# A change to a kernel

A Trainium2 kernel in Tile for eight cores. Each change is traced through the code before it is run; then its result is given, and at the end why.

## The inputs

From the reference program:

~~~python
kernel_name = 'mk_decoder_preln_d1_seqx_r8_f31f26'
~~~

The reference program's inputs, by name, type and shape, before any split over the cores:

~~~text
x: bfloat16 [16, 128, 128]
ctx_512: bfloat16 [16, 128, 64]
L0_attn_A_log: bfloat16 [128, 16]
L0_attn_D_param: bfloat16 [128]
L0_attn_Wd: bfloat16 [128, 128]
L0_attn_bd: bfloat16 [128]
L0_attn_WB: bfloat16 [128, 16]
L0_attn_bB: bfloat16 [16]
L0_attn_WC: bfloat16 [128, 16]
L0_attn_bC: bfloat16 [16]
L0_attn_Wr: bfloat16 [128, 4]
L0_attn_br: bfloat16 [4]
L0_attn_up_w: bfloat16 [4, 128, 512]
L0_attn_up_b: bfloat16 [4, 512]
L0_attn_down_w: bfloat16 [4, 512, 128]
L0_attn_down_b: bfloat16 [4, 128]
L0_attn_ln_w: bfloat16 [128]
L0_attn_ln_b: bfloat16 [128]
L0_xattn_Wq: bfloat16 [128, 128]
L0_xattn_bq: bfloat16 [128]
L0_xattn_Wk: bfloat16 [64, 128]
L0_xattn_bk: bfloat16 [128]
L0_xattn_Wv: bfloat16 [64, 128]
L0_xattn_bv: bfloat16 [128]
L0_ffn_wg: bfloat16 [128, 8]
L0_ffn_fc1_w: bfloat16 [8, 512, 128]
L0_ffn_fc1_b: bfloat16 [8, 512]
L0_ffn_fc2_w: bfloat16 [8, 512, 128]
L0_ffn_fc2_b: bfloat16 [8, 128]
L0_ffn_ln_gamma: bfloat16 [128]
L0_ffn_ln_beta: bfloat16 [128]
~~~

## The kernel

This version passes the check below. Lines that stand in the diff are not repeated here, as marked.

~~~python
import ml_dtypes
import numpy as np
from concourse import dve_ops, mybir
from concourse.kernels.custom_comms.mesh import tile_mesh_allgather_device
import concourse.bass as bass
F32 = mybir.dt.float32
BF = mybir.dt.bfloat16
F16 = mybir.dt.float16
I32 = mybir.dt.int32
U32 = mybir.dt.uint32
A = mybir.AluOpType
AF = mybir.ActivationFunctionType
X = mybir.AxisListType.X
CORES = ("core_a", "core_b", "hbm")
# ... lines 15 to 20 stand in the diff
def kernel(tc, ins, outs):
    nc = tc.nc
    v, act, pool, pe, sp = nc.vector, nc.scalar, nc.gpsimd, nc.tensor, nc.sync
    def P(name):
# ... lines 25 to 31 stand in the diff
    for r in range(8):
        before[r, :, :r] = 1.0
    before_d = nc.inline_tensor(before, "before")
    iota_d = nc.inline_tensor(np.tile(np.arange(8, dtype=np.float32), (128, 1)), "iota8")
# ... lines 36 to 43 stand in the diff
            n_big[0] += 1
            return pbig.tile(shape, dt, tag="big", name=f"big{n_big[0]}")
        def small(shape, dt=F32):
            n_big[0] += 1
            return psm.tile(shape, dt, tag="sm", name=f"sm{n_big[0]}")
        def load(name, shape, ap, eng, dt=BF):
# ... lines 50 to 219 stand in the diff
                    v.tensor_tensor(out=h[b][:, :, t : t + 1], in0=aa[b][:, :, t : t + 1], in1=h[b][:, :, t - 1 : t], op=A.mult)
                    v.tensor_tensor(out=h[b][:, :, t : t + 1], in0=h[b][:, :, t : t + 1], in1=bt[b][:, :, t : t + 1], op=A.add)
                    src = h[b]
                else:
# ... lines 224 to 235 stand in the diff
                pe.transpose(tp[:64, b, :], ctx[:, b, :], kbf[:])
            pe.transpose(tp[:, 2, :], wq[:], kbf[:])
            ctxT = w.tile([64, NB, 128], BF, name="ctxT")
            wqT = w.tile([128, 128], BF, name="wqT")
            act.copy(ctxT[:], tp[:64, 0:NB, :])
            act.copy(wqT[:], tp[:, 2, :])
            kp = small([128, NB, 128])
            pe.matmul(kp[:].rearrange("p b k -> p (b k)"), wkk[:], ctxT[:].rearrange("p b k -> p (b k)"), start=True, stop=True)
            kT = w.tile([128, NB, 128], F16, name="kT")
            bk32 = w.tile([D, 1], F32, name="bk32")
            pool.tensor_copy(bk32[:], bkc[:])
            act.activation(kT[:], kp[:], AF.Identity, bias=bk32[:])
            mp = small([128, NB, 128])
            pe.matmul(mp[:].rearrange("p b k -> p (b k)"), wqT[:], kT[:].rearrange("p b k -> p (b k)"), start=True, stop=True)
# ... lines 250 to 298 stand in the diff
            act.activation(hid[:], p[:], AF.Silu)
# ... lines 300 to 308 stand in the diff
            v.max_index(ix[:], m8[:], lg[b][:])
            ixf = wk.tile([T, 1], F32, name="ixf")
            v.tensor_copy(ixf[:], ix[:, 0:1])
            nd = wk.tile([T, E1], F32, name="nd")
            v.tensor_scalar(out=nd[:], in0=lg[b][:, 0:E1], scalar1=m8[:, 0:1], scalar2=None, op0=A.subtract)
            pr = wk.tile([T, E1], F32, name="pr")
            pool.tensor_tensor(out=pr[:], in0=econst[:, 0:E1], in1=nd[:], op=A.pow)
            sm = wk.tile([T, 1], F32, name="smx")
            v.reduce_sum(out=sm[:], in_=pr[:], axis=X)
# ... lines 318 to 326 stand in the diff
            acc = ss
            for e in range(E1):
                nacc = wk.tile([T, D], F32, name=f"acc{e % 2}")
                v.scalar_tensor_tensor(out=nacc[:], in0=yo[:, e, :], scalar=g[:, e : e + 1], in1=acc[:], op0=A.mult, op1=A.add)
                acc = nacc
            mv = mean_var("ln1", acc[:])
            rs = rstd_pool("ln1", mv)
            t = wk.tile([T, D], F32, name="lt")
            v.scalar_tensor_tensor(out=t[:], in0=acc[:], scalar=mv[:, 0:1], in1=lnw[:], op0=A.subtract, op1=A.mult)
            x1 = wk.tile([T, D], F32, name="x1")
            v.scalar_tensor_tensor(out=x1[:], in0=t[:], scalar=rs[:], in1=x0b[:, b, :], op0=A.mult, op1=A.add)
            return x1
        def norm_T(name, src):
            mv = mean_var(name, src[:])
            rs = rstd_pool(name, mv)
            n = wk.tile([T, D], F16, name=f"n_{name}")
            v.tensor_scalar(out=n[:], in0=src[:], scalar1=mv[:, 0:1], scalar2=rs[:], op0=A.subtract, op1=A.mult)
            p = small([128, T], F16)
            pe.transpose(p[:], n[:], id16)
            nT = wk.tile([128, T], F16, name=f"nT_{name}")
            v.tensor_copy(nT[:], p[:])
            return n, nT
# ... lines 349 to 363 stand in the diff
            o = small([T, 132])
            pe.matmul(o[:, 0:129], pT[:], vaug[:, b, 0:129], start=True, stop=True)
            rc = wk.tile([T, 1], F32, name="rc")
            v.reciprocal(rc[:], o[:, 128:129])
            x2 = wk.tile([T, D], F32, name="x2")
            v.scalar_tensor_tensor(out=x2[:], in0=o[:, 0:128], scalar=rc[:], in1=x1[:], op0=A.mult, op1=A.add)
            return x2
        mk = w.tile([T, NB, 16], F16, name="mk")
        gt = w.tile([T, NB, 16], F32, name="gt")
        def route2(b, nT):
            lp = small([T, E2])
            pe.matmul(lp[:], nT[:], wg[:], start=True, stop=True)
            l8 = wk.tile([T, 8], F32, name="l8")
            v.tensor_copy(l8[:], lp[:])
            m8 = wk.tile([T, 8], F32, name="m82")
            ix = wk.tile([T, 8], U32, name="ix2")
            v.max(out=m8[:], in_=l8[:])
            v.max_index(ix[:], m8[:], l8[:])
            ixf = wk.tile([T, 2], F32, name="ixf2")
            v.tensor_copy(ixf[:], ix[:, 0:2])
            for k in range(2):
                v.tensor_scalar(out=mk[:, b, 8 * k : 8 * k + 8], in0=iota[:], scalar1=ixf[:, k : k + 1], scalar2=None, op0=A.is_equal)
            d = wk.tile([T, 1], F32, name="d2")
            v.tensor_tensor(out=d[:], in0=m8[:, 1:2], in1=m8[:, 0:1], op=A.subtract)
            r = wk.tile([T, 2], F32, name="r2")
            pool.tensor_tensor(out=r[:, 1:2], in0=econst[:, 0:1], in1=d[:], op=A.pow)
            g = wk.tile([T, 2], F32, name="gg2")
            v.tensor_scalar(out=g[:, 0:1], in0=r[:, 1:2], scalar1=1.0, scalar2=None, op0=A.add)
            v.reciprocal(g[:, 0:1], g[:, 0:1])
            v.tensor_tensor(out=g[:, 1:2], in0=g[:, 0:1], in1=r[:, 1:2], op=A.mult)
# ... lines 394 to 408 stand in the diff
        def capacity():
            ct = small([128, 3, 16])
            pe.matmul(ct[:, 2, :], one16, mk[:, 0, :], start=True, stop=False)
            pe.matmul(ct[:, 2, :], one16, mk[:, 1, :], start=False, stop=True)
            mine = w.tile([128, 16], F32, name="cnt_mine")
            v.tensor_copy(mine[:], ct[:, 2, :])
            pe.matmul(ct[:, 0, :], tri16, mk[:, 0, :], start=True, stop=True)
            pe.matmul(ct[:, 1, :], one16, mk[:, 0, :], start=True, stop=False)
            pe.matmul(ct[:, 1, :], tri16, mk[:, 1, :], start=False, stop=True)
            cum = w.tile([128, 2, 16], F32, name="cum")
            v.tensor_copy(cum[:], ct[:, 0:2, :])
            tile_mesh_allgather_device(tc, cnt_all[:], mine[:], "R p f -> S p R f", replica_groups=GROUPS)
            pm = w.tile([128, 8, 16], F32, name="pm")
            v.tensor_tensor(out=pm[:], in0=cnt_all[:], in1=bef[:].unsqueeze(2).to_broadcast([128, 8, 16]), op=A.mult)
            base = w.tile([128, 16], F32, name="base")
            v.reduce_sum(out=base[:], in_=pm[:].rearrange("p r j -> p j r"), axis=X)
            tot = w.tile([128, 8], F32, name="tot")
            v.reduce_sum(out=tot[:], in_=cnt_all[:, :, 0:8].rearrange("p r j -> p j r"), axis=X)
            v.tensor_tensor(out=base[:, 8:16], in0=base[:, 8:16], in1=tot[:], op=A.add)
            v.tensor_tensor(out=cum[:], in0=cum[:], in1=base[:].unsqueeze(1).to_broadcast([128, 2, 16]), op=A.add)
            v.scalar_tensor_tensor(out=cum[:], in0=cum[:], scalar=CAP + 0.5, in1=gt[:], op0=A.is_le, op1=A.mult)
            v.tensor_tensor(out=gfin[:], in0=cum[:, :, 0:8], in1=cum[:, :, 8:16], op=A.add)
# ... lines 431 to 441 stand in the diff
            v.scalar_tensor_tensor(out=t[:], in0=acc[:], scalar=mv[:, 0:1], in1=gam[:], op0=A.subtract, op1=A.mult)
            o = w.tile([T, D], BF, name=f"o{b}")
            v.scalar_tensor_tensor(out=o[:], in0=t[:], scalar=rs[:], in1=x2b[:], op0=A.mult, op1=A.add)
# ... lines 445 to 480 stand in the diff
~~~

## The check

Each version is built for the chip and then run in the instruction-level simulator with its race detector on. The run must end, and the outputs must be finite and agree with the reference within bounds. A version can fail by a data race, a semaphore race, a deadlock, NaN or inf, wrong values, a read of memory that it has not written, or a refusal by the build. The simulator fills memory that was never written with NaN and refuses most reads of bytes that still belong to an earlier tile. Tile gives a tile its slot at its first write; tiles of one tag take their slots in the order in which the code first writes them, while other ready work may be reordered; a deadlock over slots is found when the kernel is built. The race detector takes semaphore waits and drains, with what follows from them, as order. Queue order serves between TensorE's matmuls and transposes, except in the row-tile case below; on another engine it does not order a compute instruction's write after an earlier compute instruction's read, whatever the distance. It also counts as data races, when nothing orders them, two engines on one PSUM bank and 32-partition quadrant, reads included; two matmuls from different row tiles of one tiling mode into one bank and quadrant; and two Pool instructions in which different Q7 cores both read or both write the same 16 partitions, the cores being counted from each operand's start partition. A wait on an engine's compute instruction covers its earlier compute instructions. Most reads of SBUF or PSUM bytes last written under another tensor's name are refused, padding included.

## Change 1, to the kernel above

~~~diff
--- before.py
+++ after.py
@@ -15,6 +15,7 @@
 NB, T, D, S = 2, 128, 128, 16
 E1, E2, C = 4, 8, 4
 CAP = 640.0
+WARM = 14
 GROUPS = [list(range(8))]
 def input_shard_spec():
     return {"x": (CORES, None, None), "ctx_512": (CORES, None, None)}
@@ -25,7 +26,7 @@
         return ins[name].ap() if hasattr(ins[name], "ap") and callable(ins[name].ap) else ins[name][:]
     eye = np.eye(128)
     tri = np.triu(np.ones((128, 128)))
-    c16 = np.concatenate([eye, tri, np.ones((128, 128))], 1).astype(np.float16)
+    c16 = np.concatenate([eye, tri, np.ones((128, 128)), np.eye(128, 1) @ np.ones((1, 128))], 1).astype(np.float16)
     c16_d = nc.inline_tensor(c16, "c16")
     cbf_d = nc.inline_tensor(eye.astype(ml_dtypes.bfloat16), "cbf")
     before = np.zeros((8, 128, 8), np.float32)
@@ -36,8 +37,8 @@
     with (
         tc.sbuf_pool(name="w", bufs=1) as w,
         tc.sbuf_pool(name="wk", bufs=2) as wk,
-        tc.psum_pool(name="big", bufs=3) as pbig,
-        tc.psum_pool(name="sm", bufs=2) as psm,
+        tc.psum_pool(name="big", bufs=2) as pbig,
+        tc.psum_pool(name="sm", bufs=4) as psm,
     ):
         n_big = [0]
         def big(shape, dt=F32):
@@ -50,170 +51,187 @@
             t = w.tile(shape, dt, name=name)
             eng.dma_start(out=t[:], in_=ap)
             return t
+        def padded(name, shape):
+            t = w.tile(shape, BF, name=name)
+            pool.memset(t[:], 0.0)
+            return t
         def bc(ap, n=128):
             return ap[:].unsqueeze(0).to_broadcast([n, ap.shape[0]])
-        x_tok = load("x_tok", [T, NB, D], P("x").rearrange("b t d -> t b d"), sp)
-        k16 = load("k16", [128, 384], c16_d[:, :], act, F16)
+        warm = w.tile([128, 512], F16, name="warm")
+        v.memset(warm[:], 0.0)
+        eps5 = w.tile([128, 1], F32, name="eps5")
+        v.memset(eps5[:], 1e-5)
+        nc.scalar.preload_act_table_set("natural_log_exp_and_others")
+        x_tok = w.tile([T, NB, D], BF, name="x_tok")
+        for b in range(NB):
+            sp.dma_start(out=x_tok[:, b, :], in_=P("x")[b])
+        k16 = load("k16", [128, 512], c16_d[:, :], act, F16)
+        alog = load("alog", [D, S], P("L0_attn_A_log")[:, :], act)
+        wbc = padded("wbc", [D, 128])
+        bbc = padded("bbc", [128, 1])
         wd = load("wd", [D, D], P("L0_attn_Wd")[:, :], sp)
-        wb = load("wb", [D, S], P("L0_attn_WB")[:, :], act)
-        wc = load("wc", [D, S], P("L0_attn_WC")[:, :], sp)
-        alog = load("alog", [D, S], P("L0_attn_A_log")[:, :], act)
-        bd = load("bd", [D, 1], P("L0_attn_bd").unsqueeze(1), sp)
-        bBr = load("bBr", [1, S], P("L0_attn_bB").unsqueeze(0), sp)
-        bCr = load("bCr", [1, S], P("L0_attn_bC").unsqueeze(0), sp)
+        sp.dma_start(out=wbc[:, 0:S], in_=P("L0_attn_WB")[:, :])
+        act.dma_start(out=wbc[:, S : 2 * S], in_=P("L0_attn_WC")[:, :])
+        bd = load("bd", [D, 1], P("L0_attn_bd").unsqueeze(1), act)
+        sp.dma_start(out=bbc[0:S, :], in_=P("L0_attn_bB").unsqueeze(1))
+        sp.dma_start(out=bbc[S : 2 * S, :], in_=P("L0_attn_bC").unsqueeze(1))
         dcol = load("dcol", [D, 1], P("L0_attn_D_param").unsqueeze(1), sp)
         dbc = load("dbc", [128, D], bc(P("L0_attn_D_param")), sp)
         kbf = load("kbf", [128, 128], cbf_d[:, :], sp)
+        upb = padded("upb", [128, 128])
+        sp.dma_start(out=upb[:, 0:16].rearrange("p (e c) -> p e c", c=C), in_=P("L0_attn_up_b").rearrange("e (p c) -> p e c", c=C))
+        wr = load("wr", [D, E1], P("L0_attn_Wr")[:, :], sp)
+        brb = load("brb", [128, E1], bc(P("L0_attn_br")), sp)
+        up = load("up", [D, E1, 512], P("L0_attn_up_w").rearrange("e d f -> d e f"), sp)
+        dn = load("dn", [128, E1, C, D], P("L0_attn_down_w").rearrange("e (p c) d -> p e c d", c=C), sp)
+        dnb = padded("dnb", [128, E1, D])
+        sp.dma_start(out=dnb[0:1, :, :], in_=P("L0_attn_down_b").unsqueeze(0))
         ctx = load("ctx", [128, NB, 64], P("ctx_512").rearrange("b k d -> k b d"), sp)
         wq = load("wq", [D, D], P("L0_xattn_Wq")[:, :], sp)
         wkk = load("wkk", [64, D], P("L0_xattn_Wk")[:, :], sp)
         wv = load("wv", [64, D], P("L0_xattn_Wv")[:, :], sp)
         bqc = load("bqc", [D, 1], P("L0_xattn_bq").unsqueeze(1), sp)
         bkc = load("bkc", [D, 1], P("L0_xattn_bk").unsqueeze(1), sp)
-        bvr = load("bvr", [1, D], P("L0_xattn_bv").unsqueeze(0), sp)
-        wr = load("wr", [D, E1], P("L0_attn_Wr")[:, :], sp)
-        brr = load("brr", [1, E1], P("L0_attn_br").unsqueeze(0), sp)
-        upb = load("upb", [128, E1, C], P("L0_attn_up_b").rearrange("e (p c) -> p e c", c=C), sp)
-        up = load("up", [D, E1, 512], P("L0_attn_up_w").rearrange("e d f -> d e f"), sp)
-        dn = load("dn", [128, E1, C, D], P("L0_attn_down_w").rearrange("e (p c) d -> p e c d", c=C), sp)
-        dnb = load("dnb", [1, E1, D], P("L0_attn_down_b").unsqueeze(0), sp)
+        bvr = padded("bvr", [128, D])
+        sp.dma_start(out=bvr[0:1, :], in_=P("L0_xattn_bv").unsqueeze(0))
         lnw = load("lnw", [128, D], bc(P("L0_attn_ln_w")), sp)
         lnb = load("lnb", [128, D], bc(P("L0_attn_ln_b")), sp)
         fc1 = load("fc1", [128, E2, C, D], P("L0_ffn_fc1_w").rearrange("e (p c) d -> p e c d", c=C), sp)
-        f1b = load("f1b", [128, E2, C], P("L0_ffn_fc1_b").rearrange("e (p c) -> p e c", c=C), sp)
+        f1b = padded("f1b", [128, 128])
+        sp.dma_start(out=f1b[:, 0:32].rearrange("p (e c) -> p e c", c=C), in_=P("L0_ffn_fc1_b").rearrange("e (p c) -> p e c", c=C))
         fc2 = load("fc2", [128, E2, C, D], P("L0_ffn_fc2_w").rearrange("e (p c) d -> p e c d", c=C), sp)
-        f2b = load("f2b", [1, E2, D], P("L0_ffn_fc2_b").unsqueeze(0), sp)
+        f2b = padded("f2b", [128, E2, D])
+        sp.dma_start(out=f2b[0:1, :, :], in_=P("L0_ffn_fc2_b").unsqueeze(0))
         wg = load("wg", [D, E2], P("L0_ffn_wg")[:, :], sp)
         gam = load("gam", [128, D], bc(P("L0_ffn_ln_gamma")), sp)
         bet = load("bet", [128, D], bc(P("L0_ffn_ln_beta")), sp)
         iota = load("iota", [128, 8], iota_d[:, :], sp, F32)
-        pid = pool.partition_id()
-        bef = w.tile([128, 8], F32, name="bef")
-        pool.dma_start(out=bef[:], in_=before_d[bass.ds(pid, 1), :, :].rearrange("o p r -> (o p) r"))
-        id16, tri16, one16 = k16[:, 0:128], k16[:, 128:256], k16[:, 256:384]
-        onerow = one16[0:1, :]
-        eye32 = w.tile([128, 128], F32, name="eye32")
-        pool.tensor_copy(eye32[:], id16)
-        wr32 = w.tile([128, E1], F32, name="wr32")
-        pool.tensor_copy(wr32[:], wr[:])
-        br32 = w.tile([1, E1], F32, name="br32")
-        pool.tensor_copy(br32[:], brr[:])
-        one32 = w.tile([1, 128], F32, name="one32")
-        pool.memset(one32[:], 1.0)
-        eps5 = w.tile([128, 1], F32, name="eps5")
-        pool.memset(eps5[:], 1e-5)
-        nhalf = w.tile([128, 2], F32, name="nhalf")
-        pool.memset(nhalf[:], -0.5)
-        econst = w.tile([128, 8], F32, name="econst")
-        pool.memset(econst[:], float(np.e))
+        id16, tri16, one16, sel0 = (k16[:, 128 * i : 128 * i + 128] for i in range(4))
         def mean_var(name, src):
             st = wk.tile([128, 6], F32, name=f"st_{name}")
             mv = wk.tile([128, 2], F32, name=f"mv_{name}")
             v.bn_stats(out=st[:], in_=src)
             v.bn_aggr(out=mv[:], in_=st[:])
             return mv
+        def rstd_act(name, mv):
+            rs = wk.tile([128, 1], F32, name=f"rs_{name}")
+            act.activation(rs[:], mv[:, 1:2], AF.Ln, bias=eps5[:])
+            act.activation(rs[:], rs[:], AF.Exp, scale=-0.5)
+            return rs
         def rstd_pool(name, mv):
             ve = wk.tile([128, 1], F32, name=f"ve_{name}")
             rs = wk.tile([128, 1], F32, name=f"rs_{name}")
             v.tensor_scalar(out=ve[:], in0=mv[:, 1:2], scalar1=1e-5, scalar2=None, op0=A.add)
             pool.tensor_tensor(out=rs[:], in0=ve[:], in1=nhalf[:, 0:1], op=A.pow)
             return rs
-        st0 = w.tile([128, NB, 6], F32, name="st0")
-        mv0 = w.tile([128, NB, 2], F32, name="mv0")
-        for b in range(NB):
-            v.bn_stats(out=st0[:, b, :], in_=x_tok[:, b, :])
-            v.bn_aggr(out=mv0[:, b, :], in_=st0[:, b, :])
-        rs0 = w.tile([128, NB], F32, name="rs0")
-        act.activation(rs0[:], mv0[:, :, 1], AF.Ln, bias=eps5[:])
-        act.activation(rs0[:], rs0[:], AF.Exp, scale=-0.5)
-        xn = w.tile([128, NB, D], F16, name="xn")
-        for b in range(NB):
-            v.tensor_scalar(out=xn[:, b, :], in0=x_tok[:, b, :], scalar1=mv0[:, b, 0:1], scalar2=rs0[:, b : b + 1], op0=A.subtract, op1=A.mult)
-        xn32 = w.tile([128, NB, D], F32, name="xn32")
-        for b in range(NB):
-            pool.tensor_scalar(out=xn32[:, b, :], in0=x_tok[:, b, :], scalar1=mv0[:, b, 0:1], scalar2=rs0[:, b : b + 1], op0=A.subtract, op1=A.mult)
-        xT_p = small([128, NB, T], F16)
-        for b in range(NB):
-            pe.transpose(xT_p[:, b, :], xn[:, b, :], id16)
-        xnT = w.tile([128, NB, T], F16, name="xnT")
-        v.tensor_copy(xnT[:], xT_p[:])
-        z = small([128, NB, T])
-        pe.matmul(z[:].rearrange("p b t -> p (b t)"), wd[:], xnT[:].rearrange("p b t -> p (b t)"), start=True, stop=True)
+        wp = big([128, 2, 512])
+        for i in range(WARM):
+            pe.matmul(wp[:, 0, :], warm[:, 0:128], warm[:], start=i == 0, stop=i == WARM - 1)
+        nhalf = w.tile([128, 1], F32, name="nhalf")
+        econst = w.tile([128, 8], F32, name="econst")
+        expA = w.tile([D, S], F16, name="expA")
+        act.activation(expA[:], alog[:], AF.Exp)
         bd32 = w.tile([D, 1], F32, name="bd32")
         pool.tensor_copy(bd32[:], bd[:])
-        za = w.tile([128, NB, T], F32, name="za")
-        zr = w.tile([128, NB, T], F32, name="zr")
-        act.activation(za[:], z[:], AF.Abs, bias=bd32[:])
-        v.tensor_scalar(out=zr[:], in0=z[:], scalar1=bd32[:], scalar2=0.0, op0=A.add, op1=A.max)
-        act.activation(za[:], za[:], AF.Exp, scale=-1.0)
-        act.activation(za[:], za[:], AF.Ln, bias=1.0)
+        bbc32 = w.tile([128, 1], F32, name="bbc32")
+        pool.tensor_copy(bbc32[:], bbc[:])
+        dgA = w.tile([128, S, 128], F16, name="dgA")
+        HS = 8
+        def lay(s0):
+            pool.tensor_tensor(out=dgA[:, s0 : s0 + HS, :], in0=id16.unsqueeze(1).to_broadcast([128, HS, 128]),
+                               in1=expA[:, s0 : s0 + HS].unsqueeze(2).to_broadcast([128, HS, 128]), op=A.mult)
+        lay(0)
+        xn = w.tile([128, NB, D], F16, name="xn")
+        xnT = w.tile([128, NB, T], F16, name="xnT")
         dl = w.tile([128, NB, T], F16, name="dl")
-        v.tensor_tensor(out=dl[:], in0=za[:], in1=zr[:], op=A.add)
-        aneg = w.tile([D, S], F32, name="aneg")
-        act.activation(aneg[:], alog[:], AF.Exp)
-        pool.tensor_scalar(out=aneg[:], in0=aneg[:], scalar1=-1.0, scalar2=0.0, op0=A.mult, op1=A.add)
-        dgA = w.tile([128, S, 128], F16, name="dgA")
-        for s in range(S):
-            v.tensor_scalar(out=dgA[:, s, :], in0=id16, scalar1=aneg[:, s : s + 1], scalar2=None, op0=A.mult)
-        xnD = w.tile([128, NB, D], F32, name="xnD")
-        x0b = w.tile([128, NB, D], F32, name="x0b")
+        BT = w.tile([128, NB, T], F16, name="BT")
+        mvs, rss = [], []
         for b in range(NB):
-            pool.tensor_tensor(out=xnD[:, b, :], in0=xn32[:, b, :], in1=dbc[:], op=A.mult)
-            pool.tensor_tensor(out=x0b[:, b, :], in0=x_tok[:, b, :], in1=lnb[:], op=A.add)
-        x32_p = small([128, NB, T])
-        for b in range(NB):
-            pe.transpose(x32_p[:, b, :], xn32[:, b, :], eye32[:])
-        xnT32 = w.tile([128, NB, T], F32, name="xnT32")
-        act.copy(xnT32[:], x32_p[:])
-        dcol32 = w.tile([D, 1], F32, name="dcol32")
-        pool.tensor_copy(dcol32[:], dcol[:])
+            mv = mean_var("ln0", x_tok[:, b, :])
+            rs = rstd_act("ln0", mv)
+            mvs.append(mv)
+            rss.append(rs)
+            v.tensor_scalar(out=xn[:, b, :], in0=x_tok[:, b, :], scalar1=mv[:, 0:1], scalar2=rs[:], op0=A.subtract, op1=A.mult)
+            xT_p = small([128, T], F16)
+            pe.transpose(xT_p[:], xn[:, b, :], id16)
+            v.tensor_copy(xnT[:, b, :], xT_p[:])
+            z = small([128, 2, T])
+            pe.matmul(z[:, 0, :], wd[:], xnT[:, b, :], start=True, stop=True)
+            pe.matmul(z[:, 1, :], wbc[:], xnT[:, b, :], start=True, stop=True)
+            za = wk.tile([128, T], F32, name="za")
+            zr = wk.tile([128, T], F32, name="zr")
+            act.activation(za[:], z[:, 0, :], AF.Abs, bias=bd32[:])
+            v.tensor_scalar(out=BT[:, b, :], in0=z[:, 1, :], scalar1=bbc32[:], scalar2=None, op0=A.add)
+            v.tensor_scalar(out=zr[:], in0=z[:, 0, :], scalar1=bd32[:], scalar2=0.0, op0=A.add, op1=A.max)
+            act.activation(za[:], za[:], AF.Exp, scale=-1.0)
+            act.activation(za[:], za[:], AF.Ln, bias=1.0)
+            v.tensor_tensor(out=dl[:, b, :], in0=za[:], in1=zr[:], op=A.add)
+            if b == 0:
+                lay(HS)
         h = [w.tile([128, S, T], F16, name=f"h{b}") for b in range(NB)]
         hc = [w.tile([128, S, T], F16, name=f"hc{b}") for b in range(NB)]
         aa = [w.tile([128, S, T], F16, name=f"aa{b}") for b in range(NB)]
         bt = [w.tile([128, S, T], F16, name=f"bt{b}") for b in range(NB)]
         csb = [w.tile([128, S, T], F16, name=f"csb{b}") for b in range(NB)]
         bsb = [w.tile([128, S, T], F16, name=f"bsb{b}") for b in range(NB)]
-        HS = 8
-        def project(dst, wt, brow, b, s0):
+        def spread(b, r0):
             p = big([128, HS, T])
-            for q in range(HS // 4):
-                s1 = s0 + 4 * q
-                pe.matmul(p[:, 4 * q : 4 * q + 4, :], onerow, brow[0:1, s1 : s1 + 4].unsqueeze(2).to_broadcast([1, 4, T]), start=True, stop=False)
-                for j in range(4):
-                    pe.matmul(p[:, 4 * q + j, :], wt[:, s1 + j : s1 + j + 1].to_broadcast([128, 128]), xnT[:, b, :], start=False, stop=j == 3)
-            act.copy(dst[:, s0 : s0 + HS, :], p[:])
-        def scan_front(b, s0):
+            for j in range(HS):
+                pe.matmul(p[:, j, :], id16[:, r0 + j : r0 + j + 1].to_broadcast([128, 128]), BT[:, b, :], start=True, stop=True)
+            return p
+        def front_a(b, s0):
             hs = slice(s0, s0 + HS)
-            project(bsb[b], wb, bBr, b, s0)
             p = big([128, HS, T])
             for j in range(HS):
                 pe.matmul(p[:, j, :], dgA[:, s0 + j, :], dl[:, b, :], start=True, stop=True)
-            act.activation(aa[b][:, hs, :], p[:], AF.Exp)
+            act.activation(aa[b][:, hs, :], p[:], AF.Exp, scale=-1.0)
             pool.memset(aa[b][:, hs, 0:1], 0.0)
-            u = bt[b]
-            v.tensor_tensor(out=u[:, hs, :], in0=bsb[b][:, hs, :], in1=dl[:, b : b + 1, :].to_broadcast([128, HS, T]), op=A.mult)
-            v.tensor_scalar(out=u[:, hs, :], in0=u[:, hs, :], scalar1=2.0, scalar2=-2.0, op0=A.min, op1=A.max)
-            v.tensor_tensor(out=u[:, hs, :], in0=u[:, hs, :], in1=xnT[:, b : b + 1, :].to_broadcast([128, HS, T]), op=A.mult)
-            project(csb[b], wc, bCr, b, s0)
-        def scan_back(b, s0, g):
+        def front_b(b, s0, ueng, xeng):
+            hs = slice(s0, s0 + HS)
+            p = spread(b, s0)
+            u = bt[b][:, hs, :]
+            if b == 0 and s0 == 0:
+                src = p[:]
+            else:
+                act.copy(bsb[b][:, hs, :], p[:])
+                src = bsb[b][:, hs, :]
+            ueng.tensor_tensor(out=u, in0=src, in1=dl[:, b : b + 1, :].to_broadcast([128, HS, T]), op=A.mult)
+            v.tensor_scalar(out=u, in0=u, scalar1=2.0, scalar2=-2.0, op0=A.min, op1=A.max)
+            xeng.tensor_tensor(out=u, in0=u, in1=xnT[:, b : b + 1, :].to_broadcast([128, HS, T]), op=A.mult)
+        def front_c(b, s0):
+            act.copy(csb[b][:, s0 : s0 + HS, :], spread(b, S + s0)[:])
+        def scan_back(b, s0, g, ceng):
             hs = slice(s0, s0 + HS)
             v.tensor_tensor_scan(
                 out=h[b][:, hs, :].rearrange("p s t -> p (s t)"), data0=aa[b][:, hs, :].rearrange("p s t -> p (s t)"),
                 data1=bt[b][:, hs, :].rearrange("p s t -> p (s t)"), initial=0.0, op0=A.mult, op1=A.add)
-            v.tensor_tensor(out=hc[b][:, hs, :], in0=h[b][:, hs, :], in1=csb[b][:, hs, :], op=A.mult)
             for j in range(s0, s0 + HS):
                 pe.matmul(g[:], h[b][:, j, :], h[b][:, j, :], start=j == 0, stop=j == S - 1)
+            ceng.tensor_tensor(out=hc[b][:, hs, :], in0=h[b][:, hs, :], in1=csb[b][:, hs, :], op=A.mult)
         def clip_check(b, g):
             junk = wk.tile([128, 128], F32, name="gjunk")
             dg = wk.tile([128, 1], F32, name="gdiag")
             v.custom_op(dve_ops.TENSOR_TENSOR_REDUCE_MULT_MAX, out=junk[:], in0=g[:], in1=id16, s0=0.0, s1=1.0, accum_out=dg[:])
             fl = wk.tile([128, 1], F16, name="gflag")
             v.tensor_scalar(out=fl[:], in0=dg[:], scalar1=9900.0, scalar2=None, op0=A.is_ge)
-            cp = small([1, 1])
-            pe.matmul(cp[:], fl[:], one16[:, 0:1], start=True, stop=True)
+            cp = small([128, 1])
+            pe.matmul(cp[:], one16, fl[:], start=True, stop=True)
             ci = wk.tile([1, 1], I32, name="gcnt")
-            v.tensor_copy(ci[:], cp[:])
+            v.tensor_copy(ci[:], cp[0:1, :])
             return v.value_load(ci[0:1, 0:1])
+        ssT = [w.tile([128, T], F16, name=f"ssT{b}") for b in range(NB)]
+        ssT32 = [w.tile([128, T], F32, name=f"ssTf{b}") for b in range(NB)]
+        ss = [w.tile([T, D], F32, name=f"ss{b}") for b in range(NB)]
+        def ssm_out(b):
+            yT = small([128, T])
+            for s in range(S):
+                pe.matmul(yT[:], id16, hc[b][:, s, :], start=s == 0, stop=s == S - 1)
+            v.scalar_tensor_tensor(out=ssT[b][:], in0=xnT32[:, b, :], scalar=dcol32[:], in1=yT[:], op0=A.mult, op1=A.add)
+            v.scalar_tensor_tensor(out=ssT32[b][:], in0=xnT32[:, b, :], scalar=dcol32[:], in1=yT[:], op0=A.mult, op1=A.add)
+            y = small([T, 128])
+            for s in range(S):
+                pe.matmul(y[:], hc[b][:, s, :], id16, start=s == 0, stop=s == S - 1)
+            v.tensor_tensor(out=ss[b][:], in0=xnD[:, b, :], in1=y[:], op=A.add)
         def clip_redo(b):
             for t in range(T):
                 if t:
@@ -224,12 +242,19 @@
                     src = bt[b]
                 v.tensor_scalar(out=h[b][:, :, t : t + 1], in0=src[:, :, t : t + 1], scalar1=100.0, scalar2=-100.0, op0=A.min, op1=A.max)
             v.tensor_tensor(out=hc[b][:], in0=h[b][:], in1=csb[b][:], op=A.mult)
-        upbT = w.tile([16, 128], BF, name="upbT")
-        f1bT = w.tile([32, 128], BF, name="f1bT")
+            v.scalar_tensor_tensor(out=ssT32[b][:], in0=xnT32[:, b, :], scalar=dcol32[:], in1=hc[b][:, 0, :], op0=A.mult, op1=A.add)
+            for s in range(1, S):
+                v.tensor_tensor(out=ssT32[b][:], in0=ssT32[b][:], in1=hc[b][:, s, :], op=A.add)
+            v.tensor_copy(ssT[b][:], ssT32[b][:])
+            for i in range(4):
+                for j in range(4):
+                    v.transpose(out=ss[b][32 * i : 32 * i + 32, 32 * j : 32 * j + 32], in_=ssT32[b][32 * j : 32 * j + 32, 32 * i : 32 * i + 32])
+        upbT = w.tile([128, 128], BF, name="upbT")
+        f1bT = w.tile([128, 128], BF, name="f1bT")
         f1T = w.tile([128, E2, C, 128], BF, name="f1T")
         vaug = w.tile([128, NB, 132], F16, name="vaug")
         m16 = w.tile([128, NB, 128], F16, name="m16")
-        sb16 = w.tile([1, NB, 128], F16, name="sb16")
+        sb16 = w.tile([128, NB, 128], F16, name="sb16")
         def prep_attention():
             tp = small([128, 4, 128], BF)
             for b in range(NB):
@@ -250,49 +275,36 @@
             act.copy(m16[:], mp[:])
             sp_ = small([1, NB, 128])
             pe.matmul(sp_[:].rearrange("p b k -> p (b k)"), bqc[:], kT[:].rearrange("p b k -> p (b k)"), start=True, stop=True)
-            act.copy(sb16[:], sp_[:])
+            pool.memset(sb16[:], 0.0)
+            act.copy(sb16[0:1, :, :], sp_[:])
             vp = small([128, NB, 128])
             for b in range(NB):
                 pe.matmul(vp[:, b, :], ctxT[:, b, :], wv[:], start=True, stop=False)
-                pe.matmul(vp[:, b, :], onerow, bvr[:], start=False, stop=True)
+                pe.matmul(vp[:, b, :], sel0, bvr[:], start=False, stop=True)
             act.copy(vaug[:, :, 0:128], vp[:])
             pool.memset(vaug[:, :, 128:129], 1.0)
         def prep_up():
             tp = small([128, 128], BF)
-            pe.transpose(tp[:16, :], upb[:].rearrange("p e c -> p (e c)"), kbf[:])
-            act.copy(upbT[:], tp[:16, :])
+            pe.transpose(tp[:], upb[:], kbf[:])
+            act.copy(upbT[:], tp[:])
         def prep_ffn():
             tp = small([128, 128], BF)
-            pe.transpose(tp[:32, :], f1b[:].rearrange("p e c -> p (e c)"), kbf[:])
-            act.copy(f1bT[:], tp[:32, :])
+            pe.transpose(tp[:], f1b[:], kbf[:])
+            act.copy(f1bT[:], tp[:])
             for q in range(2):
                 p = big([128, 16, 128], BF)
                 for j in range(16):
                     e, c = divmod(16 * q + j, C)
                     pe.transpose(p[:, j, :], fc1[:, e, c, :], kbf[:])
                 act.copy(f1T[:, 4 * q : 4 * q + 4, :, :].rearrange("p e c h -> p (e c) h"), p[:])
-        def ssm_out(b):
-            yT = small([128, T])
-            for s in range(S):
-                pe.matmul(yT[:], id16, hc[b][:, s, :], start=s == 0, stop=s == S - 1)
-            ssT = wk.tile([128, T], F16, name="ssT")
-            ssT32 = wk.tile([128, T], F32, name="ssT32")
-            v.scalar_tensor_tensor(out=ssT32[:], in0=xnT32[:, b, :], scalar=dcol32[:], in1=yT[:], op0=A.mult, op1=A.add)
-            v.tensor_copy(ssT[:], ssT32[:])
-            y = small([T, 128])
-            for s in range(S):
-                pe.matmul(y[:], hc[b][:, s, :], id16, start=s == 0, stop=s == S - 1)
-            ss = wk.tile([T, D], F32, name="ss")
-            v.tensor_tensor(out=ss[:], in0=xnD[:, b, :], in1=y[:], op=A.add)
-            return ssT, ssT32, ss
         lg = [w.tile([T, 8], F32, name=f"lg{b}") for b in range(NB)]
         for b in range(NB):
             pool.memset(lg[b][:], -1e30)
-        def hidden(wT, bT, nrow, eyeT, xT, e0, name):
+        def hidden(wT, bT, xT, e0, name):
             p = big([128, 2, C, T])
             for i in range(2):
                 e = e0 + i
-                pe.matmul(p[:, i, :, :], bT[:], eyeT[:nrow, e * C : e * C + C].unsqueeze(2).to_broadcast([nrow, C, T]), start=True, stop=False)
+                pe.matmul(p[:, i, :, :], bT[:], kbf[:, e * C : e * C + C].unsqueeze(2).to_broadcast([128, C, T]), start=True, stop=False)
                 for c in range(C):
                     pe.matmul(p[:, i, c, :], wT(e, c), xT[:], start=False, stop=c == C - 1)
             hid = wk.tile([128, 2, C, T], F16, name=name)
@@ -300,9 +312,8 @@
             return hid
         def moe1(b, ssT, ssT32, ss):
             lp = small([T, E1])
-            pe.matmul(lp[:], ssT32[:], wr32[:], start=True, stop=False)
-            pe.matmul(lp[:], one32[:], br32[:], start=False, stop=True)
-            v.tensor_copy(lg[b][:, 0:E1], lp[:])
+            pe.matmul(lp[:], ssT32[:], wr32[:], start=True, stop=True)
+            v.tensor_tensor(out=lg[b][:, 0:E1], in0=lp[:], in1=brb[:], op=A.add)
             m8 = wk.tile([T, 8], F32, name="m8")
             ix = wk.tile([T, 8], U32, name="ix")
             v.max(out=m8[:], in_=lg[b][:])
@@ -318,9 +329,9 @@
             v.reciprocal(sm[:], sm[:])
             g = wk.tile([T, E1], F32, name="g1")
             v.tensor_scalar(out=g[:], in0=iota[:, 0:E1], scalar1=ixf[:], scalar2=sm[:], op0=A.is_equal, op1=A.mult)
-            hids = [hidden(lambda e, c: up[:, e, c::C], upbT, 16, kbf, ssT, e0, "hid") for e0 in range(0, E1, 2)]
+            hids = [hidden(lambda e, c: up[:, e, c::C], upbT, ssT, e0, "hid") for e0 in range(0, E1, 2)]
             yo = small([T, E1, D])
-            pe.matmul(yo[:].rearrange("t e d -> t (e d)"), onerow, dnb[:].rearrange("o e d -> o (e d)"), start=True, stop=False)
+            pe.matmul(yo[:].rearrange("t e d -> t (e d)"), sel0, dnb[:].rearrange("o e d -> o (e d)"), start=True, stop=False)
             for e in range(E1):
                 for c in range(C):
                     pe.matmul(yo[:, e, :], hids[e // 2][:, e % 2, c, :], dn[:, e, c, :], start=False, stop=e == E1 - 1 and c == C - 1)
@@ -349,15 +360,15 @@
         def xattn(b, x1):
             _, nT = norm_T("ln2", x1)
             s = small([T, 128])
-            pe.matmul(s[:], nT[:], m16[:, b, :], start=True, stop=False)
-            pe.matmul(s[:], onerow, sb16[:, b, :], start=False, stop=True)
+            pe.matmul(s[:], sel0, sb16[:, b, :], start=True, stop=False)
+            pe.matmul(s[:], nT[:], m16[:, b, :], start=False, stop=True)
             mx = wk.tile([T, 1], F32, name="mx")
             v.reduce_max(out=mx[:], in_=s[:], axis=X)
             dm = wk.tile([T, T], F16, name="dm")
             v.tensor_scalar(out=dm[:], in0=id16, scalar1=mx[:], scalar2=-1.0, op0=A.mult, op1=A.mult)
             sT = small([128, T])
-            pe.matmul(sT[:], m16[:, b, :], nT[:], start=True, stop=False)
-            pe.matmul(sT[:], sb16[:, b, :], onerow, start=False, stop=False)
+            pe.matmul(sT[:], sb16[:, b, :], sel0, start=True, stop=False)
+            pe.matmul(sT[:], m16[:, b, :], nT[:], start=False, stop=False)
             pe.matmul(sT[:], one16, dm[:], start=False, stop=True)
             pT = wk.tile([128, T], F16, name="pT")
             act.activation(pT[:], sT[:], AF.Exp)
@@ -394,15 +405,15 @@
             for k in range(2):
                 v.tensor_scalar(out=gt[:, b, 8 * k : 8 * k + 8], in0=mk[:, b, 8 * k : 8 * k + 8], scalar1=g[:, k : k + 1], scalar2=None, op0=A.mult)
         def ffn_experts(b, nT):
-            yo = big([T, E2, D])
+            yo = [small([T, 4, D]) for _ in range(2)]
             for hf in range(2):
-                pe.matmul(yo[:, 4 * hf : 4 * hf + 4, :], onerow, f2b[:, 4 * hf : 4 * hf + 4, :], start=True, stop=False)
+                pe.matmul(yo[hf][:], sel0, f2b[:, 4 * hf : 4 * hf + 4, :], start=True, stop=False)
             for e0 in range(0, E2, 2):
-                hid = hidden(lambda e, c: f1T[:, e, c, :], f1bT, 32, kbf, nT, e0, "hid2")
+                hid = hidden(lambda e, c: f1T[:, e, c, :], f1bT, nT, e0, "hid2")
                 for i in range(2):
                     e = e0 + i
                     for c in range(C):
-                        pe.matmul(yo[:, e, :], hid[:, i, c, :], fc2[:, e, c, :], start=False, stop=e % 4 == 3 and c == C - 1)
+                        pe.matmul(yo[e // 4][:, e % 4, :], hid[:, i, c, :], fc2[:, e, c, :], start=False, stop=e % 4 == 3 and c == C - 1)
             return yo
         cnt_all = w.tile([128, 8, 16], F32, name="cnt_all")
         gfin = w.tile([T, NB, 8], F32, name="gfin")
@@ -431,11 +442,13 @@
         def finish(b, x2, n, yo):
             x2b = wk.tile([T, D], F32, name="x2b")
             pool.tensor_tensor(out=x2b[:], in0=x2[:], in1=bet[:], op=A.add)
-            acc = n
+            part = [n, zero]
             for e in range(E2):
-                nacc = wk.tile([T, D], F32, name=f"facc{e % 2}")
-                v.scalar_tensor_tensor(out=nacc[:], in0=yo[:, e, :], scalar=gfin[:, b, e : e + 1], in1=acc[:], op0=A.mult, op1=A.add)
-                acc = nacc
+                nacc = wk.tile([T, D], F32, name=f"facc{e % 4}")
+                v.scalar_tensor_tensor(out=nacc[:], in0=yo[e // 4][:, e % 4, :], scalar=gfin[:, b, e : e + 1], in1=part[e % 2][:], op0=A.mult, op1=A.add)
+                part[e % 2] = nacc
+            acc = wk.tile([T, D], F32, name="facc")
+            v.tensor_tensor(out=acc[:], in0=part[0][:], in1=part[1][:], op=A.add)
             mv = mean_var("ln4", acc[:])
             rs = rstd_pool("ln4", mv)
             t = wk.tile([T, D], F32, name="ft")
@@ -445,36 +458,71 @@
             ev = w.tile([T, 8, D], BF, name=f"ev{b}")
             tile_mesh_allgather_device(tc, ev[:], o[:], "R p f -> S p R f", replica_groups=GROUPS)
             sp.dma_start(out=outs[0].rearrange("(r b) t d -> b t r d", b=NB)[b], in_=ev[:])
-        def scan(b):
-            for s0 in range(0, S, HS):
-                scan_front(b, s0)
-            g = small([T, T])
-            for s0 in range(0, S, HS):
-                scan_back(b, s0, g)
-            return g
-        g = scan(0)
+        front_b(0, 0, v, v)
+        front_a(0, 0)
+        front_b(0, HS, v, pool)
+        front_a(0, HS)
+        g = small([T, T])
+        front_c(0, 0)
+        front_c(0, HS)
+        scan_back(0, 0, g, v)
+        pool.memset(nhalf[:], -0.5)
+        pool.memset(econst[:], float(np.e))
+        eye32 = w.tile([128, 128], F32, name="eye32")
+        pool.tensor_copy(eye32[:], id16)
+        dcol32 = w.tile([D, 1], F32, name="dcol32")
+        pool.tensor_copy(dcol32[:], dcol[:])
+        xn32 = w.tile([128, NB, D], F32, name="xn32")
+        xnD = w.tile([128, NB, D], F32, name="xnD")
+        x0b = w.tile([128, NB, D], F32, name="x0b")
+        x32_p = small([128, NB, T])
+        xnT32 = w.tile([128, NB, T], F32, name="xnT32")
+        for b in range(NB):
+            v.tensor_scalar(out=xn32[:, b, :], in0=x_tok[:, b, :], scalar1=mvs[b][:, 0:1], scalar2=rss[b][:], op0=A.subtract, op1=A.mult)
+            pe.transpose(x32_p[:, b, :], xn32[:, b, :], eye32[:])
+            pool.tensor_tensor(out=xnD[:, b, :], in0=xn32[:, b, :], in1=dbc[:], op=A.mult)
+        act.copy(xnT32[:], x32_p[:])
+        scan_back(0, HS, g, v)
+        front_b(1, 0, v, pool)
+        front_a(1, 0)
+        front_b(1, HS, v, pool)
+        front_a(1, HS)
+        ssm_out(0)
+        flag = clip_check(0, g)
+        front_c(1, 0)
+        front_c(1, HS)
+        wr32 = w.tile([128, E1], F32, name="wr32")
+        pool.tensor_copy(wr32[:], wr[:])
+        for b in range(NB):
+            pool.memset(lg[b][:], -1e30)
+            pool.tensor_tensor(out=x0b[:, b, :], in0=x_tok[:, b, :], in1=lnb[:], op=A.add)
+        zero = w.tile([T, D], F16, name="zero")
+        pool.memset(zero[:], 0.0)
         prep_up()
         prep_attention()
         prep_ffn()
-        flag = clip_check(0, g)
+        pid = pool.partition_id()
+        bef = w.tile([128, 8], F32, name="bef")
+        pool.dma_start(out=bef[:], in_=before_d[bass.ds(pid, 1), :, :].rearrange("o p r -> (o p) r"))
         with tc.If(flag > 0):
             clip_redo(0)
-        g = scan(1)
-        ssT, ssT32, ss = ssm_out(0)
-        x1_0 = moe1(0, ssT, ssT32, ss)
-        x2_0 = xattn(0, x1_0)
+        g = small([T, T])
+        scan_back(1, 0, g, pool)
+        scan_back(1, HS, g, v)
+        ssm_out(1)
         flag = clip_check(1, g)
+        x1_0 = moe1(0, ssT[0], ssT32[0], ss[0])
         with tc.If(flag > 0):
             clip_redo(1)
-        ssT, ssT32, ss = ssm_out(1)
-        x1_1 = moe1(1, ssT, ssT32, ss)
-        x2_1 = xattn(1, x1_1)
+        x1_1 = moe1(1, ssT[1], ssT32[1], ss[1])
+        x2_0 = xattn(0, x1_0)
         n0, n0T = norm_T("ln3", x2_0)
         route2(0, n0T)
-        yo0 = ffn_experts(0, n0T)
+        x2_1 = xattn(1, x1_1)
         n1, n1T = norm_T("ln3", x2_1)
         route2(1, n1T)
         capacity()
+        yo0 = ffn_experts(0, n0T)
         yo1 = ffn_experts(1, n1T)
         finish(0, x2_0, n0, yo0)
         finish(1, x2_1, n1, yo1)
~~~

### Trace

1. Hunks in order.
- `WARM`; `c16` widens to [128,512] with `sel0`.
- PSUM pools: `big` 3 to 2 slots, `sm` 2 to 4 slots.
- Loads: `padded` buffers (`wbc`, `bbc`, `upb`, `dnb`, `bvr`, `f1b`, `f2b`), `x_tok` in two DMAs, `brb` broadcast.
- Front: warm matmuls, per-batch norm, `expA` on ScalarE, `dgA` laid on Pool, `BT`, `spread`, `front_a/b/c`, `scan_back` with a chosen engine.
- `clip_check` count over 128 rows; `ssm_out` moved with persistent `ss*` tiles; `clip_redo` finishes them itself.
- Bias matmuls outside `hidden` use K=128 with `sel0`; `hidden` drops `nrow`.
- `moe1` bias on VectorE; `xattn` bias matmul first; FFN `yo` becomes two `sm` tiles.
- `finish` has two partial sums; the main order is rewritten.

2. PSUM space. `big([128, 2, 512])` is 4096 B, two banks; two slots take 4. Four `sm` slots take 4. The total is 8 of 8 banks. `big([128, 16, 128], BF)` is also 4096 B, and `small([T, 4, D])` is 2048 B, exactly one bank.

3. Can `sm` slots deadlock? First writes in order: `xT_p`, `z` (b=0), `xT_p`, `z` (b=1), `g`, `x32_p`, `yT`, `y`, `cp`. While `g` is open, `x32_p` is released by `act.copy(xnT32[:], x32_p[:])`, which waits only on transposes, so three slots circulate. Next come `prep_*`, each released by a copy, then the second `g`, `yT`, `y`, `cp`. In the tail, `ct` is released by the `cum` copy; `yo0` then takes two slots and `yo1` two, four in all. No `small` is requested after them, and `finish` releases them. `hidden` uses `big` only. No cycle.

4. `big` with two slots: `wp` is first and has no reader, so only its TensorE writes precede the next owner, also TensorE. Then `front_b` and `front_a` each take a slot that VectorE or ScalarE frees without a later `big`. The two `hids` of `moe1` are each evacuated by the `Silu` activation. Closed.

5. `wk` tags have two slots. `mv_ln0` and `rs_ln0` are allocated once per batch, so `mvs[b]` and `rss[b]` both stay valid for the later `xn32`. `n_ln3`, `nT_ln3`, `x1`, `x2` each have two live tiles at most: `n0T` is read by `ffn_experts(0)` after `n1T` exists, and that is two. `facc0` to `facc3` get two per `finish`, each consumed two trips on. `ssT`, `ssT32`, `ss` are separate `w` tiles.

6. Is the projection right? `wbc` columns 0..15 are WB, 16..31 WC, the rest zero by memset, with DMAs into disjoint columns afterwards. `z[:, 1, :]` is `wbc.T @ xnT`; `BT` adds `bbc32`. In `spread`, the stationary column `id16[:, r0 + j]` repeated 128 times gives `out[m, t] = BT[r0 + j, t]`. For C the call passes `S + s0`: 16..23, then 24..31. Correct. The first B half reads PSUM directly through VectorE (`v` is passed for `ueng`), so Pool never touches PSUM; that instruction has one PSUM tensor input.

7. Decay sign: `expA` is positive, `dgA` is diagonal, and `AF.Exp, scale=-1.0` gives exp(-dl·expA), the former value. `dgA` was already F16, so rounding hardly moves. `lay(0)` fills s 0..7 and `lay(HS)` 8..15, both before `front_a` in the code.

8. Accumulation flags. In `spread`, four 128-column matmuls share a bank, all `start=True`. Each clears the bank's bits but no data, and none accumulates, so the values stand. `z` is the same. In `hidden`, bank i is opened over all 512 columns by the bias matmul, then four c trips add into it. In `ffn_experts`, `yo[hf]` is opened by `sel0` over its 512 columns, and e=0..3 or 4..7 add. `xattn` now opens with the bias and adds afterwards. The Trainium skill's PSUM page says a matmul without `first_mm` adds where the bit is set; every column here has it set.

9. `sel0` is `np.eye(128,1) @ np.ones((1,128))`: row 0 ones, others zero. As stationary it yields `rhs[0, n]` on every token; as moving in `sT` it yields `sb16[0, m]`. Rows 1..127 of `dnb`, `bvr`, `f2b`, `sb16` must be written, since the matmuls read them although `sel0` is zero there; each has a full memset before the row-0 write. `upb` columns 16..127 and `f1b` columns 32..127 are memset too, so `upbT` and `f1bT` have no unwritten rows.

10. Two engines on a bank: ScalarE reads `z[:, 0, :]` and VectorE reads both halves. Tile serialises two engines' same-bank accesses of one tensor, and two live PSUM tiles never share a bank. `yT` is read by VectorE only.

11. Row tiles: `vp` mixes K=64 (`ctxT`) and K=128 (`sel0`), both starting at row 0, so they are not different row tiles of one mode. The K=1 matmuls are gone.

12. Pool: every new operand starts at partition 0, so each core stays on its own 16 partitions. In-place `xeng` multiplies and `hc` on Pool are SBUF F16. Cross-engine order on `bt`, `hc`, `aa` is Tile's.

13. Do late definitions precede use? `nhalf`, `econst`, `eye32`, `dcol32`, `xnT32`, `xnD` are written before `ssm_out(0)`; `wr32`, `x0b`, `lg`, `zero` before `moe1(0)`. No printed line still names `onerow`, `br32`, `one32` or `aneg`. `lg` is merely memset twice.

14. Clip branch: `clip_redo` now sums 16 `hc` slices plus the D term into `ssT32`, and swaps 32×32 blocks with their positions exchanged, a full transpose. It writes `ss`, which `moe1` reads after the If. All on VectorE; block transposes SBUF to SBUF are what that engine does. In `clip_check`, `one16.T @ fl` gives the count on all rows, and row 0 is loaded.

15. `finish`: even e start from `n`, odd from `zero`, and the sum is the same. Growth in SBUF is about 5 KiB on a base of roughly 110 KiB for pool `w` alone, far from 208. The Trainium skill does not say how `preload_act_table_set` is checked; the named set exists.

16. No fault found. The riskiest new accesses are the K=128 bias reads of padded tiles, closed by `pool.memset(t[:], 0.0)`, and four live `yo` tiles in four slots, closed by no later `small`. A pass is expected; residual doubt lies in builder behaviour for the preload call and the rewritten If.

Verdict before the run: it passes the check (chance of passing: 80 in 100).

### Result

The version passed the check.

## Why change 1 passed

A near version read memory that it had not written, or went out of bounds:

~~~text
concourse.bass_interp.WorkerFailure: Worker process crashed during simulation: 1 (exit code 1), 2 (exit code 1), 3 (exit code 1), 4 (exit code 1), 5 (exit code 1), 6 (exit code 1), 7 (exit code 1), 8 (exit code 1)
Worker 1 raised RuntimeError: Attempt to read data for sbuf tensor csb0_269 (id: 69) accessed memory that's uninitialized
(The other workers' errors are in this exception's `raised`, and on stderr.)
~~~

From that version to this one:

~~~diff
--- before.py
+++ after.py
@@ -464,7 +464,7 @@
         front_a(0, HS)
         g = small([T, T])
-        scan_back(0, 0, g, v)
         front_c(0, 0)
         front_c(0, HS)
+        scan_back(0, 0, g, v)
         pool.memset(nhalf[:], -0.5)
         pool.memset(econst[:], float(np.e))
~~~

One place where a small move in the code breaks the kernel is the main order around `csb`. `scan_back` ends with `in0=h[b][:, hs, :], in1=csb[b][:, hs, :]`, and the only writer of `csb` is the ScalarE copy in `front_c`. Dependencies come from the access history as the code is traced: a read gets an edge from writes already issued, and none from a later one.

This version calls `front_c(0, 0)` and `front_c(0, HS)` before `scan_back(0, 0, g, v)`. Slices 0..7 and 8..15 of `csb0` therefore have writers when the two multiplies read them. Batch 1 likewise calls both `front_c(1, ...)` before its `scan_back`.

The near version differs only in calling `scan_back(0, 0, g, v)` first. Its `hc` multiply reads slices 0..7 of `csb[0]` while no write precedes it. The message names `csb0_269` as "uninitialized"; it does not name the reading instruction, but `scan_back(0, 0, g, v)` is the only `csb[0]` reader moved ahead of its writer. In the kernel before the change, `scan` ran `scan_front`, with its `project(csb[b], ...)`, before `scan_back`. The rule rests on the code's order and the tracing of access history; the message confirms the unwritten read.

On a chip. No chip run of this version is shown, and a pass in the simulator leaves that open.

The trace in hindsight. The forecast was right, but no step tested the order that the near version breaks. Step 13 asked the right question, "Do late definitions precede use?", of other tiles and omitted `csb`; step 12 listed only `bt`, `hc`, `aa`.

Step 5 is false in "each consumed two trips on": that holds for e=0..5, while the results of e=6 and e=7 are read by the final `tensor_tensor` add.

Step 3 is false in "each released by a copy": `kp` in `prep_attention` is released by the `AF.Identity` activation that writes `kT`. That is also one ScalarE read with no later `small` before it, so the conclusion holds.

Step 15's base of "roughly 110 KiB" was a guess, with no sum shown. The result settles the step 16 doubts about the preload call and the build for this version. Whether the clip branch ran is not shown.

To carry over. When a fused helper is split into separately called parts, list for each tile a part reads the call that writes it, and check that this call comes earlier in the code for every slice and batch.
